# A change to a kernel

A Trainium2 kernel in raw Bass. Each change is traced through the code before it is run; then its result is given, and at the end why.

## The inputs

From the reference program:

~~~python
kernel_name = 'mk_xattn_ffn_d2_seqx_r4_43a457'
~~~

The reference program's inputs, by name, type and shape:

~~~text
x: float32 [16, 256, 256]
ctx_1024: float32 [16, 256, 256]
L0_xattn_igate_w: float32 [8, 768]
L0_xattn_igate_b: float32 [8]
L0_xattn_fgate_w: float32 [8, 768]
L0_xattn_fgate_b: float32 [8]
L0_xattn_ln_scale: float32 [256]
L0_ffn_gate_w: float32 [16, 256]
L0_ffn_Wg: float32 [16, 512, 256]
L0_ffn_Wu: float32 [16, 512, 256]
L0_ffn_Wd: float32 [16, 256, 512]
L0_ffn_Ws_g: float32 [512, 256]
L0_ffn_Ws_u: float32 [512, 256]
L0_ffn_Ws_d: float32 [256, 512]
L1_ffn_Wg: float32 [256, 8]
L1_ffn_bg: float32 [8]
L1_ffn_W1: float32 [8, 256, 1024]
L1_ffn_b1: float32 [8, 1024]
L1_ffn_W2: float32 [8, 1024, 256]
L1_ffn_b2: float32 [8, 256]
L1_ffn_gamma: float32 [256]
L1_ffn_beta: float32 [256]
~~~

## The kernel

This version passes the check below. Parts that the changes do not touch are left out, as marked.

~~~python
import numpy as np
import concourse.bass as bass
from concourse import mybir
from contextlib import ExitStack
FP = mybir.dt.float32
BF = mybir.dt.bfloat16
U32 = mybir.dt.uint32
I32 = mybir.dt.int32
FR = mybir.dt.float32r
ALU = mybir.AluOpType
ACT = mybir.ActivationFunctionType
AX = mybir.AxisListType
B, S, D, NH = 16, 256, 256, 8
# ... lines 14 to 23 left out
class Sig:
    def __init__(self, sem):
        self.sem, self.n, self.end, self.at = sem, 0, 0, {}
    def up(self, *key, by=1):
        self.n += by
        self.at[key] = self.n
        return self.sem, by
    def of(self, *key):
        if not self.end:
            return self.sem, 1
        return self.sem, self.at[key]
    def all(self):
        return self.sem, self.end or 1
class Bank:
    def __init__(self, t):
        self.t, self.until = t, None
    def take(self, sig, *key):
        was, self.until = self.until, (sig, key)
        return was[0].of(*was[1]) if was else None
class Turns:
    def __init__(self, banks):
        self.banks, self.i, self.got = banks, -1, {}
    def take(self, use, sig, *key):
        self.i = (self.i + 1) % len(self.banks)
        bank = self.banks[self.i]
        self.got[use] = bank.t
        return bank.t, bank.take(sig, *key)
    def of(self, *use):
        return self.got.get(use, self.banks[0].t)
# ... lines 53 to 59 left out
def build(nc, A, out):
    ctx = ExitStack()
    with ctx:
# ... lines 63 to 78 left out
        quad = ctx.enter_context(nc.psum_tensor("quad", [128, 4, 512], FP))
        banks = [Bank(quad[:, i, :]) for i in range(4)]
        banks += [Bank(ctx.enter_context(nc.psum_tensor(f"pb{i}", [128, 512], FP))) for i in range(4, 8)]
# ... lines 82 to 85 left out
        class Mem:
            def __init__(self):
                self.st = ExitStack()
            def sb(self, name, shape, dt=FP):
                return self.st.enter_context(nc.sbuf_tensor(name, shape, dt))
# ... lines 91 to 108 left out
        const_g = sig("const_pool")
        stage_done = sig("stage_done")
        M1 = Mem()
        gw0 = M1.sb("gw0", [128, 2, 6, 8])
        gw = M1.sb("gw", [128, 2, 4, 32])
        gb = M1.sb("gb", [128, 2])
        lns = M1.sb("lns", [128, D])
        rw = M1.sb("rw", [128, 2, E0])
        rth = M1.sb("rth", [128, 2, E0], FR)
        rtl = M1.sb("rtl", [128, 2, E0], FR)
        wsh = M1.sb("wsh", [128, 3, 1024], FR)
        wsl = M1.sb("wsl", [128, 3, 1024], FR)
# ... lines 121 to 124 left out
        cb = M1.ring("cb", 2, [128, 2, D])
        cT = M1.ring("cT", 8, [128, 2, S])
        qT = M1.ring("qT", 8, [128, 2, S])
        qsm = M1.ring("qsm", 2, [128, 2, 16])
        tsm = M1.ring("tsm", 2, [128, 2, 2, 16])
        Hh = M1.ring("hTh", 2, [128, 2, 512], FR)
        Hl = M1.ring("hTl", 2, [128, 2, 512], FR)
        x1 = M1.ring("x1", 6, [128, 2, D])
        MB = M1.ring("MB", 2, [128, NH, S])
        Dm = M1.ring("Dm", 2, [128, 2, NH, 128])
        V = M1.ring("V1", 2, [128, 2, NH, 33])
        wV = M1.ring("wV", 2, [128, NH, 33])
        KV = M1.ring("KV", 2, [128, 2, 4, 33])
# ... lines 138 to 147 left out
        gf = M1.sb("gf", [128, 512])
# ... lines 149 to 157 left out
        small_ld, ws_ld, rw_ld = sig("small_loaded"), sig("shared_w_loaded"), sig("router_w_loaded")
# ... lines 159 to 166 left out
        pe_prep, pe_att = sig("pe_prep"), sig("pe_attend")
        pe_tail, pe_ffn = sig("pe_tail"), sig("pe_shared")
        v_w, a_w = sig("dve_weights"), sig("act_weights")
        v_prep, v_att, v_tail = sig("dve_prep"), sig("dve_attend"), sig("dve_tail")
        v_ffn, v_rt = sig("dve_shared"), sig("dve_route")
        a_prep, a_att, a_tail = sig("act_prep"), sig("act_attend"), sig("act_tail")
# ... lines 173 to 191 stand in the diff
            pe.wait_ge(*const_g.of("stri"))
            def q_transposed(b):
                bank, was = misc.take(("q", b), a_prep, "qT", b)
# ... lines 195 to 202 left out
            def gates(g):
                bank, was = misc.take(("gate", g), v_prep, "rows", g)
# ... lines 205 to 219 left out
            def gate_cols(g):
# ... lines 221 to 229 left out
            def scores(b):
                if b:
                    pe.wait_ge(*a_att.of("O", b - 1))
                    pe.wait_ge(*v_att.of("Oa", b - 1))
                pe.wait_ge(*a_prep.of("qT", b))
                for c in range(2):
                    for k in range(2):
                        s0 = 256 * c + 128 * k
                        for r in range(4):
                            hs = slice(32 * r, 32 * r + 32)
# ... lines 240 to 270 stand in the diff
                if was:
                    pe.wait_ge(*was)
                pe.wait_ge(*v_tail.of(b, "Ht"))
# ... lines 274 to 278 left out
            def router(b):
                bank, was = misc.take(("lg", b), a_tail, "lg", b)
                if was:
                    pe.wait_ge(*was)
                if b == 0:
                    pe.wait_ge(*v_w.of("router"))
                pe.wait_ge(*v_tail.of(b, "Hl"))
                p = b // 2 % 2
                for c in range(2):
                    ts = slice(256 * (b % 2) + 128 * c, 256 * (b % 2) + 128 * c + 128)
                    n = 0
                    for a_, b_ in ((Hh, rth), (Hl, rth), (Hh, rtl)):
                        for k in range(2):
# ... lines 292 to 312 stand in the diff
                    pe.wait_ge(*was)
                if tt == 0:
                    pe.wait_ge(*g_ffn.of("hl", p, 3))
                n = 0
                for f in range(4):
                    for a_, b_ in ((hhs, wsh), (hhs, wsl), (hls, wsh)):
# ... lines 319 to 321 left out
                ins.then_inc(*pe_ffn.up("dn", p, tt))
            def scores_transposed(r):
                bank, was = misc.take(("sc", r), a_rt, "sc", r)
# ... lines 325 to 330 left out
            def picks_transposed(r):
                bank, was = misc.take(("ix", r), v_rt, "idx", r)
                if was:
                    pe.wait_ge(*was)
# ... lines 335 to 388 stand in the diff
            v.memset(epsc[:, :], R32 * 1e-6).then_inc(*v_w.up("eps"))
            def norm_x(b):
                s = qsm[b % 2]
# ... lines 392 to 401 left out
            def norm_q(b):
# ... lines 403 to 407 left out
            def forget_1(g):
# ... lines 409 to 413 left out
                v.scalar_tensor_tensor(out=r_e[:, :], in0=r_z[:, :], scalar=-1.0, in1=r_z[:, :],
                                       op0=ALU.mult, op1=ALU.min).then_inc(*v_prep.up("e", g))
            def forget_2(g):
                v.wait_ge(*a_prep.of("ln", g))
                v.scalar_tensor_tensor(out=r_z[:, :], in0=r_z[:, :], scalar=0.0, in1=r_l[:, :],
                                       op0=ALU.min, op1=ALU.subtract).then_inc(*v_prep.up("z", g))
                v.wait_ge(*v_prep.of("z", g))
                v.tensor_tensor_scan(r_cs[:, :], ones[:, 0:256], r_z[:, :], 0.0, ALU.mult, ALU.add).then_inc(*v_prep.up("cs", g))
                v.wait_ge(*v_prep.of("cs", g))
                v.tensor_tensor(r_a[:, :], r_ig[:, :], r_cs[:, :], ALU.subtract).then_inc(*v_prep.up("a", g))
                v.wait_ge(*v_prep.of("a", g))
                v.tensor_tensor_scan(r_M[:, :], r_a[:, :], r_a[:, :], -3.0e38, ALU.max, ALU.max).then_inc(*v_prep.up("M", g))
# ... lines 426 to 447 stand in the diff
                v.tensor_tensor(o, o, quad[:, 1, 0:264].rearrange("p (h d) -> p h d", h=8), ALU.add).then_inc(*v_att.up("Oa", b))
            def tail_heads(b):
                o, n_, s = Oo[b % 2], nn[b % 2], tsm[b % 2]
                v.wait_ge(*a_att.of("O", b))
                v.wait_ge(*v_att.of("Oa", b))
                v.scalar_tensor_tensor(out=n_[:, 0, :, :], in0=o[:, :, :, 32], scalar=-1.0, in1=o[:, :, :, 32],
                                       op0=ALU.mult, op1=ALU.max).then_inc(*v_tail.up(b, "abs"))
                v.wait_ge(*v_tail.of(b, "abs"))
                v.scalar_tensor_tensor(out=n_[:, 1, :, :], in0=n_[:, 0, :, :], scalar=R32 * 1e-6, in1=cols[b // 4 % 2][:, 2:4, heads(b)],
                                       op0=ALU.add, op1=ALU.max).then_inc(*v_tail.up(b, "max"))
                v.wait_ge(*v_tail.of(b, "max"))
                v.reciprocal(n_[:, 0, :, :], n_[:, 1, :, :]).then_inc(*v_tail.up(b, "rec"))
                v.wait_ge(*v_tail.of(b, "rec"))
# ... lines 461 to 479 left out
            def tail_residual(b):
# ... lines 481 to 496 left out
            def tail_norm(b):
# ... lines 498 to 505 left out
            def split_h(b):
                v.wait_ge(*a_tail.of("Hh", b))
                ts = slice(256 * (b % 2), 256 * (b % 2) + 256)
                v.tensor_tensor(Hl[b // 2 % 2][:, :, ts], misc.of("H", b)[:, :].rearrange("p (k t) -> p k t", k=2),
                                Hh[b // 2 % 2][:, :, ts], ALU.subtract).then_inc(*v_tail.up(b, "Hl"))
            def gate_up(p, f):
# ... lines 512 to 515 left out
                v.tensor_tensor(gf[:, :], gs[f % 2][:, :], banks[5].t[:, :], ALU.mult).then_inc(*v_ffn.up("gf", p, f))
            def add_down(p, tt):
# ... lines 518 to 522 left out
            def route_max(r):
# ... lines 524 to 528 left out
            def route_prob(r):
# ... lines 530 to 536 left out
            def route_pick(r, rounds=range(4)):
# ... lines 538 to 546 left out
            def route_rounds(r, rounds):
                for rd in rounds:
# ... lines 549 to 557 left out
                    else:
                        v.tensor_scalar(ixf[:, :], ix[:, :], bof[:, 0:1], None, ALU.add).then_inc(*v_rt.up("ixf", r))
            def route_lists(r):
                v.wait_ge(*pe_tail.of("ix", r))
                bank = misc.of("ix", r)
                for bl in range(8):
                    jj, bg = bl % 4, 2 * r + bl // 4
                    ps = slice(32 * jj, 32 * jj + 32)
# ... lines 566 to 650 stand in the diff
            def q_copy(b):
                a.wait_ge(*pe_prep.of("q", b))
                if b >= 8:
                    a.wait_ge(*pe_att.of("qKV", b - 8))
                a.copy(qT[b % 8][:, :, :], misc.of("q", b)[:, :].rearrange("p (k t) -> p k t", k=2)).then_inc(*a_prep.up("qT", b))
            def forget_log(g):
                a.wait_ge(*v_prep.of("e", g))
                a.activation(r_l[:, :], r_e[:, :], ACT.Exp).then_inc(*a_prep.up("exp", g))
                a.wait_ge(*a_prep.of("exp", g))
                a.activation(r_l[:, :], r_l[:, :], ACT.Ln, bias=ones[:, 0:1]).then_inc(*a_prep.up("ln", g))
            def forget_exp(g):
                a.wait_ge(*v_prep.of("t", g))
                a.activation(r_ee[:, :], r_t[:, :], ACT.Exp, scale=-1.0)
                a.activation(r_wf[:, 0:128], r_a[:, 0:128], ACT.Exp, bias=r_nM[:, 127:128])
                a.activation(r_wf[:, 128:256], r_nM[:, 128:256], ACT.Exp, bias=r_M[:, 127:128]).then_inc(*a_prep.up("wf", g))
            def cols_copy(g):
# ... lines 667 to 678 left out
            def v_copy(b):
# ... lines 680 to 685 left out
            def decay(b, c):
# ... lines 687 to 699 left out
            def o_copy(b):
                a.wait_ge(*pe_att.of("CV", b, 0))
                if b >= 2:
                    a.wait_ge(*v_tail.of(b - 2, "h"))
                a.copy(Oo[b % 2][:, 0, :, :], quad[:, 0, 0:264].rearrange("p (h d) -> p h d", h=8)).then_inc(*a_att.up("O", b))
            def h_copy(b):
# ... lines 706 to 711 left out
            def logits(b):
                a.wait_ge(*pe_tail.of("lg", b))
                a.copy(lgt[b // 8][:, :, b % 8, :], misc.of("lg", b)[:, 0:2 * E0].rearrange("p (c e) -> p c e", c=2)
                       ).then_inc(*a_tail.up("lg", b))
            def gelu(p, f):
                a.wait_ge(*pe_ffn.of("up", p, f, 0))
                if p or f >= 2:
                    a.wait_ge(*v_ffn.of("gf", *((p, f - 2) if f >= 2 else (p - 1, f + 2))))
                a.activation(gs[f % 2][:, :], banks[4].t[:, :], ACT.Gelu).then_inc(*a_ffn.up("gelu", p, f))
            def h_round(p, f):
                a.wait_ge(*v_ffn.of("gf", p, f))
                if f == 0 and p:
                    a.wait_ge(*pe_ffn.of("dn", p - 1, 3))
                a.copy(hhs[:, f, :], gf[:, :]).then_inc(*a_ffn.up("hh", p, f))
            def route_exp(r):
                l3 = lgt[r][:, :, :, :].rearrange("p c b e -> p (c b) e")
                a.wait_ge(*v_rt.of("sub", r))
                a.activation(l3, l3, ACT.Exp).then_inc(*a_rt.up("exp", r))
            def route_scores(r):
                a.wait_ge(*pe_tail.of("sc", r))
# ... lines 732 to 796 stand in the diff
            g.memset(gw[:, :, :, :], 0.0).then_inc(*const_g.up("gb0"))
            g.memset(ones[:, :], 1.0)
            g.memset(mhalf[:, :], -0.5).then_inc(*const_g.up("ones"))
            g.iota(pint[:, 0:1], [[0, 1]], base=0, channel_multiplier=1).then_inc(*const_g.up("pint"))
            for b in range(2):
                ins = g.memset(V[b][:, :, :, 32:33], 1.0)
            ins.then_inc(*const_g.up("V1"))
            g.wait_ge(*const_g.of("ones"))
            g.affine_select(out=ident[:, :], in_=ident[:, :], compare_op=ALU.not_equal, fill=1.0,
                            base=0, pattern=[[-1, 128]], channel_multiplier=1).then_inc(*const_g.up("id"))
            g.affine_select(out=hm4[:, :], in_=ones[:, 0:4], compare_op=ALU.is_ge, fill=0.0,
                            base=0, pattern=[[-32, 4]], channel_multiplier=1).then_inc(*const_g.up("hm0"))
# ... lines 809 to 820 left out
            def norm_x(b):
                g.wait_ge(*v_prep.of("ag", b))
                rsqrt(qsm[b % 2][:, :, :], g_prep, "r", b)
            def weigh_v(b):
# ... lines 825 to 828 left out
                g.tensor_tensor(wV[b % 2][:, :, :], V[b % 2][:, 0, :, :],
                                cols[b // 4 % 2][:, 4, heads(b)].unsqueeze(2).to_broadcast([128, 8, 33]), ALU.mult).then_inc(*g_att.up("wV", b))
            def causal(b, c):
# ... lines 832 to 834 left out
                g.affine_select(out=m, in_=m, compare_op=ALU.is_ge, fill=-1e30, base=0,
                                pattern=[[0, NH], [1, 128]], channel_multiplier=-1).then_inc(*g_att.up("M", b, c))
            def tail_h(b):
                g.wait_ge(*v_tail.of(b, "ha"))
                rsqrt(tsm[b % 2][:, 0, :, :], g_tail, "h", b)
            def tail_x(b):
                g.wait_ge(*v_tail.of(b, "xa"))
                rsqrt(tsm[b % 2][:, 1, :, :], g_tail, "x", b)
# ... lines 843 to 877 stand in the diff
                    sp.wait_ge(*pe_prep.of("q", b - 4))
                sp.dma_start(xp[b % 4][:, :, :], by_chunk(A["x"][rows(b), :])).then_inc(*xp_ld[b % 4].up(b, by=16))
            def ctxT_in(b):
                if b >= 8:
                    sp.wait_ge(*pe_att.of("S", b - 8))
                sp.dma_start(cT[b % 8][:, :, :], A["ctxT"][:, rows(b)].rearrange("(k p) t -> p k t", p=128)
                             ).then_inc(*cT_ld[b % 8].up(b, by=16))
            def ctx_in(b):
                if b >= 2:
                    sp.wait_ge(*pe_att.of("KV", b - 2))
                sp.dma_start(cb[b % 2][:, :, :], by_chunk(A["ctx"][rows(b), :])).then_inc(*cb_ld[b % 2].up(b, by=16))
            def residual_in(b):
                if b >= 2:
                    sp.wait_ge(*v_tail.of(b - 2, "x1"))
                sp.dma_start(xr[b % 2][:, :, :], by_chunk(A["x"][rows(b), :])).then_inc(*xr_ld[b % 2].up(b, by=16))
# ... lines 893 to 896 left out
            def max_in(b):
# ... lines 898 to 901 left out
                sp.dma_start(MB[b % 2][:, :, :].rearrange("p h t -> p (h t)"),
                             to_all(dM[b].rearrange("h t -> (h t)"), NH * S)).then_inc(*MB_ld[b % 2].up(b, by=16))
            def h_out(b):
                sp.wait_ge(*v_tail.of(b, "Ht"))
                sp.dma_start(by_chunk(dH[rows(b), :]), Ht[b % 2][:, :, :]).then_inc(*H_st[b % 2].up(b, by=16))
            for b in range(4):
                x_in(b)
            for t, w in enumerate((A["igate_w"], A["fgate_w"])):
                sp.dma_start(gw0[:, t, :, :], w.rearrange("k p h -> p k h")).then_inc(*small_ld.up("w", t, by=16))
            for b in range(2):
                ctxT_in(b)
            sp.wait_ge(*const_g.of("gb0"))
            for t, w in enumerate((A["igate_b"], A["fgate_b"])):
                for j in range(4):
# ... lines 916 to 954 stand in the diff
        M3 = Mem()
        W1 = M3.sb("W1", [128, E1, 2, H1])
# ... lines 957 to 976 left out
        def pe_stage2(pe):
# ... lines 978 to 1001 left out
            def down(x, tt):
# ... lines 1003 to 1027 left out
        def dve_stage2(v):
# ... lines 1029 to 1037 left out
            def gate_up(x, f):
                v.wait_ge(*a_ex.of("gelu", x, f))
                v.wait_ge(*pe_ex.of("up", x, f, 1))
                v.tensor_tensor(egf[f % 2][:, :], eg[f % 2][:, :], banks[2 + f % 2].t[:, :], ALU.mult).then_inc(*v_ex.up("gf", x, f))
# ... lines 1042 to 1060 left out
        def act_stage2(a):
# ... lines 1062 to 1073 left out
            def gelu(x, f):
                a.wait_ge(*pe_ex.of("up", x, f, 0))
                if x or f >= 2:
                    a.wait_ge(*v_ex.of("gf", *((x, f - 2) if f >= 2 else (x - 1, f + 2))))
                a.activation(eg[f % 2][:, :], banks[f % 2].t[:, :], ACT.Gelu).then_inc(*a_ex.up("gelu", x, f))
# ... lines 1079 to 1181 left out
        before = M4.sb("before", [128, NT + 1, 8])
# ... lines 1183 to 1204 left out
        def pe_stage3(pe):
# ... lines 1206 to 1238 left out
            def logits(j):
# ... lines 1240 to 1516 left out
        def sp_stage3(sp):
            def ctxT_in(j):
                if j >= 2:
                    sp.wait_ge(*pe_l1.of("S", 2 * j - 3))
                sp.dma_start(c3T[j % 2][:, :, :], A["ctxT"][:, pair_rows(j)].rearrange("(k p) t -> p k t", p=128)).then_inc(*ct_ld[j % 2].up(j, by=16))
# ... lines 1522 to 1939 left out
~~~

## The check

Each version is built for the chip and then run in the instruction-level simulator with its race detector on. The run must end, and the outputs must be finite and agree with the reference within bounds. A version can fail by a data race, a semaphore race, a deadlock, NaN or inf, wrong values, a read of memory that it has not written, or a refusal by the build. The simulator fills memory that was never written with NaN and refuses most reads of bytes that still belong to an earlier tile. The race detector takes semaphore waits and drains, with what follows from them, as order. Queue order serves between TensorE's matmuls and transposes, except in the row-tile case below; on another engine it does not order a compute instruction's write after an earlier compute instruction's read, whatever the distance. It also counts as data races, when nothing orders them, two engines on one PSUM bank and 32-partition quadrant, reads included; two matmuls from different row tiles of one tiling mode into one bank and quadrant; and two Pool instructions in which different Q7 cores both read or both write the same 16 partitions, the cores being counted from each operand's start partition. A wait on an engine's compute instruction covers its earlier compute instructions. Most reads of SBUF or PSUM bytes last written under another tensor's name are refused, padding included.

## Change 1, to the kernel above

~~~diff
--- before.py
+++ after.py
@@ -173,19 +173,11 @@
         a_ffn, a_rt = sig("act_shared"), sig("act_route")
         g_prep, g_att, g_tail, g_ffn = sig("pool_prep"), sig("pool_attend"), sig("pool_tail"), sig("pool_shared")
         misc = in_turn(banks[6:8])
-        CYCLES = range(-3, 10)
-        def pair(c):
-            return (2 * c, 2 * c + 1) if 0 <= c <= 7 else ()
-        def to_prep(c):
-            return (2 * c + 6, 2 * c + 7) if 0 <= 2 * c + 6 < B else ()
-        def to_gate(c):
-            return (c + 2) // 2 if c % 2 == 0 and 0 <= (c + 2) // 2 < 4 else None
-        def group_of(c):
-            return (c + 1) // 2 if c % 2 and 0 <= (c + 1) // 2 < 4 else None
-        def ffn(c):
-            return c - 2 if 0 <= c - 2 <= 7 else None
-        def routed(c):
-            return {4: 0, 8: 1}.get(c)
+        STEPS1 = range(-7, 20)
+        def seq(b):
+            return b if 0 <= b < B else None
+        def pair_of(p):
+            return p if 0 <= p < B // 2 else None
         def heads(b):
             return slice(32 * (b % 4), 32 * (b % 4) + 8)
         def pe_stage1(pe):
@@ -240,31 +232,23 @@
                             ins = pe.matmul(quad[:, r, s0:s0 + 128], cT[b % 8][hs, k, 128 * c:128 * c + 128],
                                             qT[b % 8][hs, k, 128 * c:128 * c + 128], start=True, stop=True)
                 ins.then_inc(*pe_att.up("S", b))
-            def values(b):
-                for c in range(2):
-                    for k in range(2):
-                        if c == 0:
-                            pe.wait_ge(*v_att.of("C", b, 1, 1))
-                        for hd in range(4):
-                            h = 4 * k + hd
-                            ins = pe.matmul(quad[:, c, 33 * h:33 * h + 33], Dm[b % 2][:, c, h, :], V[b % 2][:, c, h, :], start=True, stop=True)
-                    ins.then_inc(*pe_att.up("CV", b, c))
+            def values(b, c):
+                if c == 0:
+                    pe.wait_ge(*v_att.of("C", b, 1, 1))
+                    pe.wait_ge(*a_att.of("V", b))
+                for h in range(NH):
+                    ins = pe.matmul(quad[:, c, 33 * h:33 * h + 33], Dm[b % 2][:, c, h, :], V[b % 2][:, c, h, :], start=True, stop=True)
+                ins.then_inc(*pe_att.up("CV", b, c))
             def state(b):
-                bank, was = misc.take(("KV", b), v_att, "KV", b)
-                if was:
-                    pe.wait_ge(*was)
                 pe.wait_ge(*g_att.of("wV", b))
                 for k in range(2):
-                    ins = pe.matmul(bank[:, 132 * k:132 * k + 132], cb[b % 2][:, 0, 128 * k:128 * k + 128],
+                    ins = pe.matmul(quad[:, 2, 132 * k:132 * k + 132], cb[b % 2][:, 0, 128 * k:128 * k + 128],
                                     wV[b % 2][:, 4 * k:4 * k + 4, :], start=True, stop=True)
                 ins.then_inc(*pe_att.up("KV", b))
             def from_state(b):
-                bank, was = misc.take(("qKV", b), v_att, "O", b)
-                if was:
-                    pe.wait_ge(*was)
                 pe.wait_ge(*v_att.of("KV", b))
                 for k in range(2):
-                    ins = pe.matmul(bank[:, 132 * k:132 * k + 132], qT[b % 8][:, k, 128:256], KV[b % 2][:, k, :, :], start=True, stop=True)
+                    ins = pe.matmul(quad[:, 3, 132 * k:132 * k + 132], qT[b % 8][:, k, 128:256], KV[b % 2][:, k, :, :], start=True, stop=True)
                 ins.then_inc(*pe_att.up("qKV", b))
             def h_transposed(b):
                 bank, was = misc.take(("H", b), v_tail, b, "Hl")
@@ -292,21 +276,20 @@
                             ins = pe.matmul(bank[:, E0 * c:E0 * c + E0], a_[p][:, k, ts], b_[:, k, :], start=n == 0, stop=n == 5)
                             n += 1
                 ins.then_inc(*pe_tail.up("lg", b))
-            def up(p, f):
-                for m in range(2):
-                    if p or f:
-                        pe.wait_ge(*(a_ffn.of("gelu", *prev(p, f)) if m == 0 else v_ffn.of("gf", *prev(p, f))))
-                    if f == 0 and m == 0:
-                        pe.wait_ge(*v_tail.of(2 * p + 1, "Hl"))
-                        if p == 0:
-                            pe.wait_ge(*v_w.of("ws", 2))
-                    n = 0
-                    for w, x in ((wsh, Hh), (wsh, Hl), (wsl, Hh)):
-                        for k in range(2):
-                            ins = pe.matmul(banks[4 + m].t[:, :], w[:, m, 512 * k + 128 * f:512 * k + 128 * f + 128],
-                                            x[p % 2][:, k, :], start=n == 0, stop=n == 5)
-                            n += 1
-                    ins.then_inc(*pe_ffn.up("up", p, f, m))
+            def up(p, f, m):
+                if p or f:
+                    pe.wait_ge(*(a_ffn.of("gelu", *prev(p, f)) if m == 0 else v_ffn.of("gf", *prev(p, f))))
+                if f == 0 and m == 0:
+                    pe.wait_ge(*v_tail.of(2 * p + 1, "Hl"))
+                    if p == 0:
+                        pe.wait_ge(*v_w.of("ws", 2))
+                n = 0
+                for w, x in ((wsh, Hh), (wsh, Hl), (wsl, Hh)):
+                    for k in range(2):
+                        ins = pe.matmul(banks[4 + m].t[:, :], w[:, m, 512 * k + 128 * f:512 * k + 128 * f + 128],
+                                        x[p % 2][:, k, :], start=n == 0, stop=n == 5)
+                        n += 1
+                ins.then_inc(*pe_ffn.up("up", p, f, m))
             def down(p, tt):
                 bank, was = misc.take(("dn", p, tt), v_ffn, "ys", p, tt)
                 if was:
@@ -335,54 +318,78 @@
                 pe.wait_ge(*v_rt.of("ixf", r))
                 pe.transpose(bank[0:32, 0:128], ixf[:, :], ident[:, :])
                 pe.transpose(bank[0:32, 128:256], vals[:, :], ident[:, :]).then_inc(*pe_tail.up("ix", r))
-            for c in CYCLES:
-                bs, ps, late, g, p = pair(c), to_prep(c), pair(c - 1), group_of(c), ffn(c)
-                for i in range(2):
-                    if bs:
-                        scores(bs[i])
-                    if i == 1 and late:
-                        router(late[1])
-                    if i == 1 and routed(c - 2) is not None and bs:
-                        picks_transposed(routed(c - 2))
-                    if bs:
-                        state(bs[i])
-                    if p is not None and (c, i) != (9, 0):
-                        up(p, 2 * i)
-                    if bs:
-                        values(bs[i])
-                    if i == 0 and late:
-                        h_transposed(late[1])
-                    if bs:
-                        from_state(bs[i])
+            for s in STEPS1:
+                x, y, z, q = seq(s), seq(s - 1), seq(s - 2), seq(s + 7)
+                p, p1 = pair_of(s // 2 - 2), pair_of(s // 2 - 1)
+                if x is not None:
+                    scores(x)
+                if s % 2 == 0:
                     if p is not None:
-                        up(p, 2 * i + 1)
-                if g is not None and not bs:
-                    gate_cols(g)
-                if ps:
-                    q_transposed(ps[0])
-                if bs:
-                    h_transposed(bs[0])
-                if ps:
-                    q_transposed(ps[1])
-                if g is not None and bs:
-                    gate_cols(g)
-                if c == 8:
-                    scores_transposed(1)
-                    up(7, 0)
-                if c == 9:
-                    picks_transposed(1)
-                if p is not None:
-                    down(p, 0)
-                if bs:
-                    router(bs[0])
-                if p is not None:
-                    down(p, 1)
-                    down(p, 2)
-                    down(p, 3)
-                if c == 4:
-                    scores_transposed(0)
-                if to_gate(c) is not None:
-                    gates(to_gate(c))
+                        up(p, 2, 0)
+                    if z is not None:
+                        router(z)
+                    if p is not None:
+                        up(p, 2, 1)
+                    if x is not None:
+                        values(x, 0)
+                    if p is not None:
+                        up(p, 3, 0)
+                    if x is not None:
+                        state(x)
+                    if y is not None:
+                        h_transposed(y)
+                    if x is not None:
+                        values(x, 1)
+                    if p is not None:
+                        up(p, 3, 1)
+                    if q is not None:
+                        q_transposed(q)
+                    if x is not None:
+                        from_state(x)
+                    if s == 10:
+                        scores_transposed(0)
+                    if s == 16:
+                        router(15)
+                    if s == 18:
+                        picks_transposed(1)
+                    if p1 is not None:
+                        up(p1, 0, 0)
+                    if s % 4 == 0 and 0 <= s // 4 + 1 < 4:
+                        gates(s // 4 + 1)
+                else:
+                    if p is not None:
+                        down(p, 0)
+                    if z is not None and z != 15:
+                        router(z)
+                    if p is not None:
+                        down(p, 1)
+                    if x is not None:
+                        values(x, 0)
+                    if p is not None:
+                        down(p, 2)
+                    if x is not None:
+                        state(x)
+                        values(x, 1)
+                    if p is not None:
+                        down(p, 3)
+                    if x is not None:
+                        from_state(x)
+                    if p1 is not None:
+                        up(p1, 0, 1)
+                    if y is not None:
+                        h_transposed(y)
+                    if p1 is not None:
+                        up(p1, 1, 0)
+                    if s == 17:
+                        scores_transposed(1)
+                    if s == 13:
+                        picks_transposed(0)
+                    if q is not None:
+                        q_transposed(q)
+                    if s % 4 == 1 and 0 <= (s + 3) // 4 < 4:
+                        gate_cols((s + 3) // 4)
+                    if p1 is not None:
+                        up(p1, 1, 1)
         def prev(p, f):
             return (p, f - 1) if f else (p - 1, 3)
         def dve_stage1(v):
@@ -426,22 +433,22 @@
                 v.wait_ge(*v_prep.of("M", g))
                 v.tensor_scalar(r_nM[:, :], r_M[:, :], -1.0, None, ALU.mult).then_inc(*v_prep.up("nM", g))
                 v.tensor_tensor(r_t[:, :], r_cs[:, :], r_M[:, :], ALU.add).then_inc(*v_prep.up("t", g))
-            def weigh_scores(b):
-                v.wait_ge(*pe_att.of("S", b))
-                for c in range(2):
-                    v.wait_ge(*a_att.of("D", b, c))
-                    for k in range(2):
-                        s0 = 256 * c + 128 * k
-                        d = Dm[b % 2][:, c, 4 * k:4 * k + 4, :]
-                        v.tensor_tensor(d, quad[:, :, s0:s0 + 128], d, ALU.mult).then_inc(*v_att.up("C", b, c, k))
+            def weigh_scores(b, c):
+                if c == 0:
+                    v.wait_ge(*pe_att.of("S", b))
+                v.wait_ge(*a_att.of("D", b, c))
+                for k in range(2):
+                    s0 = 256 * c + 128 * k
+                    d = Dm[b % 2][:, c, 4 * k:4 * k + 4, :]
+                    v.tensor_tensor(d, quad[:, :, s0:s0 + 128], d, ALU.mult).then_inc(*v_att.up("C", b, c, k))
             def mask_state(b):
                 v.wait_ge(*pe_att.of("KV", b))
-                v.tensor_tensor(KV[b % 2][:, :, :, :], misc.of("KV", b)[:, 0:264].rearrange("p (k h d) -> p k h d", k=2, h=4),
+                v.tensor_tensor(KV[b % 2][:, :, :, :], quad[:, 2, 0:264].rearrange("p (k h d) -> p k h d", k=2, h=4),
                                 hm4[:, :].unsqueeze(1).unsqueeze(3).to_broadcast([128, 2, 4, 33]), ALU.mult).then_inc(*v_att.up("KV", b))
             def add_state(b):
                 v.wait_ge(*pe_att.of("qKV", b))
                 o = Oo[b % 2][:, 1, :, :]
-                v.tensor_tensor(o, misc.of("qKV", b)[:, 0:264].rearrange("p (h d) -> p h d", h=8),
+                v.tensor_tensor(o, quad[:, 3, 0:264].rearrange("p (h d) -> p h d", h=8),
                                 cols[b // 4 % 2][:, 5, heads(b)].unsqueeze(2).to_broadcast([128, 8, 33]), ALU.mult).then_inc(*v_att.up("O", b))
                 v.wait_ge(*v_att.of("O", b))
                 v.wait_ge(*pe_att.of("CV", b, 1))
@@ -566,85 +573,110 @@
                     v.tensor_copy(idxJ[ps, bg, :], bank[0:32, 16 * bl:16 * bl + 16])
                     ins = v.tensor_copy(wJ[ps, bg, :], bank[0:32, 128 + 16 * bl:128 + 16 * bl + 16])
                 ins.then_inc(*v_rt.up("idx", r))
-            for c in CYCLES:
-                bs, ps, late, g, p = pair(c), to_prep(c), pair(c - 1), group_of(c), ffn(c)
-                rt = routed(c)
-                if g is not None:
-                    forget_1(g)
-                if bs:
-                    weigh_scores(bs[0])
-                    mask_state(bs[0])
-                if g is not None:
-                    forget_2(g)
-                if p is not None:
-                    gate_up(p, 0)
-                for b in ps:
-                    norm_x(b)
-                if late:
-                    split_h(late[1])
-                if bs:
-                    add_state(bs[0])
-                for b in ps:
-                    norm_q(b)
-                if c == 9:
-                    route_pick(1, range(1))
-                if p is not None:
-                    gate_up(p, 1)
-                if c == 9:
-                    route_pick(1, range(1, 3))
-                if rt is not None:
-                    route_max(rt)
-                if routed(c - 2) is not None and bs:
-                    route_lists(routed(c - 2))
-                if bs:
-                    weigh_scores(bs[1])
-                    mask_state(bs[1])
-                    tail_heads(bs[0])
-                if p is not None:
-                    gate_up(p, 2)
-                if c == 9:
-                    route_pick(1, range(3, 4))
-                if bs:
-                    tail_residual(bs[0])
-                    add_state(bs[1])
-                    tail_norm(bs[0])
-                if p is not None:
-                    gate_up(p, 3)
-                if rt is not None:
-                    route_prob(rt)
-                if bs:
-                    tail_heads(bs[1])
-                    split_h(bs[0])
-                if p is not None and c < 9:
-                    add_down(p, 0)
-                if bs:
-                    tail_residual(bs[1])
-                if p is not None and c < 9:
-                    add_down(p, 1)
-                if bs:
-                    tail_norm(bs[1])
-                if p is not None and c < 9:
-                    add_down(p, 2)
-                    add_down(p, 3)
-                if routed(c - 1) is not None and bs:
-                    route_pick(routed(c - 1))
-                if c == 9:
-                    route_lists(1)
-                    for tt in range(4):
-                        add_down(7, tt)
-                if c == -3:
-                    v.wait_ge(*small_ld.all())
-                    v.wait_ge(*const_g.of("gb0"))
-                    v.tensor_copy(gw[:, :, 0:2, 0:8], gw0[:, :, 0:2, :])
-                    v.tensor_tensor(gw[:, :, 2:4, 0:8], gw0[:, :, 2:4, :], gw0[:, :, 4:6, :], ALU.add).then_inc(*v_w.up("gates"))
-                    v.wait_ge(*rw_ld.all())
-                    v.tensor_copy(rth[:, :, :], rw[:, :, :]).then_inc(*v_w.up("rth"))
-                    v.wait_ge(*v_w.of("rth"))
-                    v.tensor_tensor(rtl[:, :, :], rw[:, :, :], rth[:, :, :], ALU.subtract).then_inc(*v_w.up("router"))
-                if c == -2:
-                    for m in range(3):
-                        v.wait_ge(*a_w.of("ws", m))
-                        v.tensor_tensor(wsl[:, m, :], ws_raw(m), wsh[:, m, :], ALU.subtract).then_inc(*v_w.up("ws", m))
+            def gate_weights():
+                v.wait_ge(*small_ld.all())
+                v.wait_ge(*const_g.of("gb0"))
+                v.tensor_copy(gw[:, :, 0:2, 0:8], gw0[:, :, 0:2, :])
+                v.tensor_tensor(gw[:, :, 2:4, 0:8], gw0[:, :, 2:4, :], gw0[:, :, 4:6, :], ALU.add).then_inc(*v_w.up("gates"))
+            def other_weights():
+                v.wait_ge(*rw_ld.all())
+                v.tensor_copy(rth[:, :, :], rw[:, :, :]).then_inc(*v_w.up("rth"))
+                v.wait_ge(*v_w.of("rth"))
+                v.tensor_tensor(rtl[:, :, :], rw[:, :, :], rth[:, :, :], ALU.subtract).then_inc(*v_w.up("router"))
+                for m in range(3):
+                    v.wait_ge(*a_w.of("ws", m))
+                    v.tensor_tensor(wsl[:, m, :], ws_raw(m), wsh[:, m, :], ALU.subtract).then_inc(*v_w.up("ws", m))
+            norm_x(0)
+            for s in STEPS1:
+                x, y, q, qn = seq(s), seq(s - 1), seq(s + 7), seq(s + 8)
+                p, p1 = pair_of(s // 2 - 2), pair_of(s // 2 - 1)
+                g = (s + 3) // 4 if s % 4 == 1 and 0 <= (s + 3) // 4 < 4 else None
+                if s % 2 == 0:
+                    if x is not None:
+                        weigh_scores(x, 0)
+                        weigh_scores(x, 1)
+                    if s == 10:
+                        route_max(0)
+                    if s == 12:
+                        route_rounds(0, range(2, 4))
+                    if s == 14:
+                        route_lists(0)
+                    if s == 18:
+                        route_pick(1, range(2))
+                    if y is not None:
+                        tail_residual(y)
+                    if p is not None:
+                        gate_up(p, 2)
+                    if s == 18:
+                        route_rounds(1, range(2, 4))
+                    if qn is not None:
+                        norm_x(qn)
+                    if y is not None:
+                        tail_norm(y)
+                    if x is not None:
+                        mask_state(x)
+                    if q is not None:
+                        norm_q(q)
+                    if y is not None:
+                        split_h(y)
+                    if s == 10:
+                        route_prob(0)
+                    if p is not None:
+                        gate_up(p, 3)
+                    if x is not None:
+                        add_state(x)
+                        tail_heads(x)
+                    if s == -6:
+                        gate_weights()
+                    if s == -4:
+                        other_weights()
+                else:
+                    if x is not None:
+                        weigh_scores(x, 0)
+                    if p is not None and s < 19:
+                        add_down(p, 0)
+                    if x is not None:
+                        weigh_scores(x, 1)
+                    if g is not None:
+                        forget_1(g)
+                    if s == 17:
+                        route_max(1)
+                    if y is not None:
+                        tail_residual(y)
+                    if p is not None and s < 19:
+                        add_down(p, 1)
+                    if g is not None:
+                        forget_2(g)
+                    if qn is not None:
+                        norm_x(qn)
+                    if x is not None:
+                        mask_state(x)
+                    if y is not None:
+                        tail_norm(y)
+                    if p is not None and s < 19:
+                        add_down(p, 2)
+                    if q is not None:
+                        norm_q(q)
+                    if s == 17:
+                        route_prob(1)
+                    if x is not None:
+                        add_state(x)
+                    if p is not None and s < 19:
+                        add_down(p, 3)
+                    if p1 is not None:
+                        gate_up(p1, 0)
+                    if s == 11:
+                        route_pick(0, range(2))
+                    if y is not None:
+                        split_h(y)
+                    if x is not None:
+                        tail_heads(x)
+                    if p1 is not None:
+                        gate_up(p1, 1)
+                    if s == 19:
+                        route_lists(1)
+                        for tt in range(4):
+                            add_down(7, tt)
         def ws_raw(m):
             return Dm[(1, 1, 0)[m]][:, (0, 1, 0)[m], :, :].rearrange("p h t -> p (h t)")
         def act_stage1(a):
@@ -732,65 +764,73 @@
                 if r:
                     a.wait_ge(*v_rt.of("ixf", r - 1))
                 a.copy(sc[0][:, :], misc.of("sc", r)[:, 0:256]).then_inc(*a_rt.up("sc", r))
-            for c in CYCLES:
-                bs, ps, late, g, p, nx = pair(c), to_prep(c), pair(c - 1), group_of(c), ffn(c), pair(c + 1)
-                rt = routed(c)
-                if g is not None:
-                    forget_log(g)
-                if p is not None:
-                    gelu(p, 0)
-                    h_round(p, 0)
-                if bs:
-                    o_copy(bs[0])
-                if late:
-                    h_copy(late[1])
-                if p is not None:
-                    gelu(p, 1)
-                    h_round(p, 1)
-                if late:
-                    logits(late[1])
-                if p is not None:
-                    gelu(p, 2)
-                if nx:
-                    v_copy(nx[0])
-                if p is not None:
-                    h_round(p, 2)
-                if bs:
-                    o_copy(bs[1])
-                if p is not None:
-                    gelu(p, 3)
-                    h_round(p, 3)
-                if g is not None:
-                    forget_exp(g)
-                if rt is not None:
-                    route_exp(rt)
-                if c == 8:
-                    route_scores(1)
-                if g is not None and not bs:
-                    cols_copy(g)
-                if ps:
-                    q_copy(ps[0])
-                if bs:
-                    h_copy(bs[0])
-                if ps:
-                    q_copy(ps[1])
-                if g is not None and bs:
-                    cols_copy(g)
-                if nx:
-                    v_copy(nx[1])
-                    decay(nx[0], 0)
-                if bs:
-                    logits(bs[0])
-                if nx:
-                    decay(nx[0], 1)
-                    decay(nx[1], 0)
-                    decay(nx[1], 1)
-                if c == 4:
-                    route_scores(0)
-                if c == -2:
-                    for m in range(3):
-                        a.wait_ge(*ws_ld.all())
-                        a.copy(wsh[:, m, :], ws_raw(m)).then_inc(*a_w.up("ws", m))
+            for s in STEPS1:
+                x, xn, y, z, q = seq(s), seq(s + 1), seq(s - 1), seq(s - 2), seq(s + 7)
+                p, p1 = pair_of(s // 2 - 2), pair_of(s // 2 - 1)
+                g = (s + 3) // 4 if s % 4 == 1 and 0 <= (s + 3) // 4 < 4 else None
+                if xn is not None:
+                    decay(xn, 0)
+                if s % 2 == 0:
+                    if p is not None:
+                        gelu(p, 2)
+                    if z is not None:
+                        logits(z)
+                    if s == 10:
+                        route_exp(0)
+                    if p is not None:
+                        h_round(p, 2)
+                    if x is not None:
+                        o_copy(x)
+                    if p is not None:
+                        gelu(p, 3)
+                    if y is not None:
+                        h_copy(y)
+                    if xn is not None:
+                        v_copy(xn)
+                    if q is not None:
+                        q_copy(q)
+                    if p is not None:
+                        h_round(p, 3)
+                    if s == 16:
+                        logits(15)
+                    if p1 is not None:
+                        gelu(p1, 0)
+                    if xn is not None:
+                        decay(xn, 1)
+                    if s == 10:
+                        route_scores(0)
+                    if s == -4:
+                        for m in range(3):
+                            a.wait_ge(*ws_ld.all())
+                            a.copy(wsh[:, m, :], ws_raw(m)).then_inc(*a_w.up("ws", m))
+                else:
+                    if z is not None and z != 15:
+                        logits(z)
+                    if g is not None:
+                        forget_log(g)
+                    if x is not None:
+                        o_copy(x)
+                    if xn is not None:
+                        decay(xn, 1)
+                        v_copy(xn)
+                    if s == 17:
+                        route_exp(1)
+                    if g is not None:
+                        forget_exp(g)
+                    if p1 is not None:
+                        h_round(p1, 0)
+                    if y is not None:
+                        h_copy(y)
+                    if p1 is not None:
+                        gelu(p1, 1)
+                    if s == 17:
+                        route_scores(1)
+                    if q is not None:
+                        q_copy(q)
+                    if g is not None:
+                        cols_copy(g)
+                    if p1 is not None:
+                        h_round(p1, 1)
         def pool_stage1(g):
             g.memset(ident[:, :], 0.0).then_inc(*const_g.up("id0"))
             g.memset(gb[:, :], 0.0)
@@ -843,35 +883,38 @@
             def split_up(p, f):
                 g.wait_ge(*a_ffn.of("hh", p, f))
                 g.tensor_tensor(hls[:, f, :], gf[:, :], hhs[:, f, :], ALU.subtract).then_inc(*g_ffn.up("hl", p, f))
-            for c in CYCLES:
-                bs, ps, p, nx = pair(c), to_prep(c), ffn(c), pair(c + 1)
-                if p is not None:
-                    split_up(p, 0)
-                for b in ps:
-                    norm_x(b)
-                if p is not None:
-                    split_up(p, 1)
-                if bs:
-                    tail_h(bs[0])
-                if p is not None:
-                    split_up(p, 2)
-                if bs:
-                    tail_x(bs[0])
-                if p is not None:
-                    split_up(p, 3)
-                if nx:
-                    causal(nx[0], 0)
-                    causal(nx[0], 1)
-                if bs:
-                    tail_h(bs[1])
-                if nx:
-                    weigh_v(nx[0])
-                    causal(nx[1], 0)
-                if bs:
-                    tail_x(bs[1])
-                if nx:
-                    causal(nx[1], 1)
-                    weigh_v(nx[1])
+            norm_x(0)
+            for s in STEPS1:
+                xn, xm, y, qn = seq(s + 1), seq(s + 2), seq(s - 1), seq(s + 8)
+                p, p1 = pair_of(s // 2 - 2), pair_of(s // 2 - 1)
+                if y is not None:
+                    tail_h(y)
+                if s % 2 == 0:
+                    if p is not None:
+                        split_up(p, 1)
+                        split_up(p, 2)
+                    if y is not None:
+                        tail_x(y)
+                    if qn is not None:
+                        norm_x(qn)
+                    if xm is not None:
+                        causal(xm, 0)
+                    if p is not None:
+                        split_up(p, 3)
+                    if xm is not None:
+                        causal(xm, 1)
+                else:
+                    if y is not None:
+                        tail_x(y)
+                    if qn is not None:
+                        norm_x(qn)
+                    if xm is not None:
+                        causal(xm, 0)
+                        causal(xm, 1)
+                    if p1 is not None:
+                        split_up(p1, 0)
+                if xn is not None:
+                    weigh_v(xn)
         def sp_stage1(sp):
             def x_in(b):
                 if b >= 4:
@@ -916,39 +959,34 @@
                     sp.dma_start(gb[32 * j:32 * j + 8, t:t + 1], w.rearrange("(n a) -> n a", a=1)).then_inc(*small_ld.up("b", t, j, by=16))
             sp.dma_start(lns[:, :], to_all(A["ln_scale"], D)).then_inc(*small_ld.up("ln", by=16))
             sp.dma_start(rw[:, :, :], A["gate_w"].rearrange("(k p) e -> p k e", p=128)).then_inc(*rw_ld.up("rw", by=16))
-            for c in CYCLES:
-                bs, nx, g, p = pair(c), pair(c + 1), group_of(c), ffn(c)
-                if c == -3:
-                    for b in (2, 3):
+            for s in STEPS1:
+                y, p = seq(s - 1), pair_of(s // 2 - 2)
+                g = (s + 3) // 4 if s % 4 == 1 and 0 <= (s + 3) // 4 < 4 else None
+                if s == -7:
+                    for b in range(2, 5):
                         ctxT_in(b)
                     for m, (w, k) in enumerate((("Ws_g", 2), ("Ws_u", 2), ("Ws_d", 4))):
                         sp.dma_start(ws_raw(m).rearrange("p (k f) -> p k f", k=k),
                                      A[w].rearrange("(k p) f -> p k f", p=128)).then_inc(*ws_ld.up(m, by=16))
-                if nx:
-                    ctx_in(nx[0])
                 if g is not None:
                     max_out(g)
-                if nx:
-                    max_in(nx[0])
-                    max_in(nx[1])
-                if c > -3:
-                    for b in to_prep(c + 1):
-                        ctxT_in(b)
-                        x_in(b)
-                if nx:
-                    ctx_in(nx[1])
-                if bs:
-                    h_out(bs[0])
-                if nx:
-                    residual_in(nx[0])
-                    residual_in(nx[1])
-                if p is not None:
+                if seq(s + 2) is not None:
+                    max_in(s + 2)
+                if seq(s + 1) is not None:
+                    ctx_in(s + 1)
+                if seq(s) is not None:
+                    residual_in(s)
+                if s > -4 and seq(s + 8) is not None:
+                    ctxT_in(s + 8)
+                if 4 <= s + 10 < B:
+                    x_in(s + 10)
+                if y is not None:
+                    h_out(y)
+                if s % 2 and p is not None:
                     for tt in range(4):
                         r0 = 512 * p + 128 * tt
                         sp.wait_ge(*v_ffn.of("ys", p, tt))
                         sp.dma_start(dACC[r0:r0 + 128, :], ys[tt % 2][:, :]).then_inc(*acc_st[tt % 2].up(p, tt, by=16))
-                if bs:
-                    h_out(bs[1])
             for s in (*acc_st, *H_st):
                 sp.wait_ge(*s.all())
         M1.st.close()
~~~

### Trace

1. The hunks, in order.
- Helpers: `CYCLES`, `pair`, `to_prep` and the rest become `STEPS1 = range(-7, 20)`, `seq`, `pair_of`.
- PE: `values` is split by c and gains a wait on `a_att.of("V", b)`. `state` and `from_state` move from `misc` to quad banks 2 and 3. `up` is split by m. The loop goes one block per step.
- DVE: `weigh_scores` is split by c, `mask_state` and `add_state` read quad 2 and 3, the weight work becomes two helpers, and the loop is new.
- ACT, Pool, SP: new loops over the same helpers.

2. Quad banks 2 and 3 first. `scores(b)` writes all four banks, and `weigh_scores(b, 1)` reads all four. Can `state(b)` write bank 2 while DVE still reads scores? In both parities PE runs `values(x, 0)` before `state(x)`, and it waits on `v_att.of("C", b, 1, 1)`, DVE's last score read. This closes bank 2, and bank 3 too.

3. Bank reuse at the next block. `scores(b)` waits on `a_att.of("O", b - 1)` and `v_att.of("Oa", b - 1)`. The ACT read is bank 0. The DVE reads are bank 2 (`mask_state`), bank 3 (`add_state`, "O") and bank 1 ("Oa", the last). A wait on Oa covers the earlier ones. In between, `o_copy` reads bank 0 while PE writes 1, 2 and 3, and `from_state` writes bank 3 after `v_att.of("KV", b)` while DVE has read bank 2. No bank is shared, so no collision as the Trainium skill's PSUM page defines it. The matmuls here each use `start=True, stop=True`, so clearing bits in a bank loses no partial sum.

4. V. Formerly V(b) was copied before `decay(b, 0)`, so C covered it. Now `decay(xn, 0)` leads the step, and in odd steps `decay(xn, 1)` also precedes `v_copy(xn)`. Does `values` read V early? The added wait `a.V` closes it. The body of `v_copy` is left out; whether the key is named so is not shown. For reuse of the slot, `state` still precedes `values(x, 1)` in both parities, so CV(b,1) still implies wV(b) was done.

5. cb and KV. `ctx_in(s+1)` waits on KV(s-1). State waits on wV, which reads the copied V, so both readers of cb are done. KV[b%2] is rewritten after pe KV(b), which is later on PE than `from_state(b-2)`.

6. Start by hand. Before the loop DVE and Pool do `norm_x(0)`. s=-7: DVE `norm_x(1)`, `norm_q(0)`; PE `q_transposed(0)`; ACT `q_copy(0)`. s=-6: `norm_x(2)` reuses qsm[0] directly after `norm_q(0)`, with only the hidden lines of `norm_x` between. Is there a write after read? The printed code does not show which columns are written first or whether a wait leads. This stays a small open risk, not a finding.

7. Inputs. Blocks 0..3 of x are loaded, then `x_in(4)` at s=-6 waits on q(0), from s=-7. cT: 0, 1, then 2..4, then `ctxT_in(5)` at s=-3, 6 at -2, 7 at -1. `gates(0)` at s=-4 needs 0..3; `gates(1)` at s=0 needs 4..7. Block 8 at s=0 waits on S(0), which opens PE's step 0. All are issued in time.

8. Gates. `gate_weights` runs at s=-6 before `gates(0)` at -4. `q_transposed(3)` at s=-4 precedes `gates(0)`. `forget` and `cols_copy(0)` run at s=-3; `max_in(0)` at -2 follows `max_out(0)` at -3; `causal(0)` is at -2, `decay(0)` at -1. The raw weights in Dm are consumed at s=-4 on ACT and DVE; ACT's `forget_exp(0)` at -3 waits on a later DVE instruction, so `decay(0, 0)` at -1 is ordered after them.

9. Slots of Hh/Hl. Block 2P is written at step 2P+1, and the old pair P-2 is last read by `up(P-2, 3, 1)` at step 2P. PE transposes 2P after that, and `h_copy` reads that transpose. Pair P is first read by `up(P, 0, 0)` at the end of step 2P+2, after `v_tail.of(2 * p + 1, "Hl")`, from `split_h(y)` in that step.

10. Deadlock in an odd middle step, s=5 (x=5, y=4, z=3, p=0, g=2). `misc` turns after `gates(2)` on bank A: down0 B, router(3) A, down1 B, down2 A, down3 B, h(4) A, q(12) B, cols A and B. Router waits on rows(2) by `forget_1(2)`; DVE has before it only scores(5) and `add_down(0, 0)`, which needs down0, already issued. down1 needs ys0. down3 needs ys1, reached after `tail_residual(4)`. `from_state` needs `mask_state(5)`, after `forget_2`; ACT's `forget_log` follows `decay(6, 0)` and `logits(3)`. h(4) needs ys2 and `tail_norm(4)`, before `add_down(2)`. q(12) needs ys3, before `gate_up(1, 0)`, whose `up(1, 0, 1)` follows `from_state`. No cycle.

11. An even step, s=10 (p=3, p1=4). up(3,2,0) waits on gelu(3,1), from s=9. h(9) waits on `tail_norm(9)`, after `gate_up(3, 2)`, which needs up(3,2,1), issued earlier. `mask_state(10)` needs KV, issued before. `from_state` then gives `add_state`. `route_max(0)` needs logits up to block 7, copied at s=9; `route_exp(0)` precedes ACT's `h_round(3, 2)`. `route_prob(0)` precedes `gate_up(3, 3)`, and `scores_transposed(0)` follows. Everything advances.

12. Routing and end. Picks(0) at s=13 follows rounds 0..1 at 11 and 2..3 at 12; its bank is wanted by h(13) at s=14, and `route_lists(0)` precedes `tail_residual(13)` on DVE. Block 15: split, router and logits all at s=16, `route_max(1)` at 17. At s=17 down0..3 take A, B, A, B and scores A; picks(1) B at 18; s=19 down0 A waits on sc(1), down1 B waits on idx(1), and DVE runs `route_lists(1)` before `add_down(7, 0)`. It ends.

13. SP in odd steps: `h_out(y)` waits on Ht(y), before `add_down(2)` on DVE, so the ys0 store is issued in time for ys[0] to be reused. `residual_in(s)` waits on x1(s-2), made at step s-1.

14. Weighing: the riskiest new access is `state` writing quad bank 2, closed by `v_att.of("C", b, 1, 1)` in `values(b, 0)`. The remaining doubt is in left-out bodies (`norm_x`, `v_copy`, `decay`) that may have leaned on the old order; if one did, a data race would come first. The printed lines support a pass.

Verdict before the run: it passes the check (chance of passing: 76 in 100).

### Result

The version passed the check. It also gave the right result on a Trainium2 chip.

## Why change 1 passed

A near version failed with a data race:

~~~text
RaceCondition: Single-core race (core 0)
READ(V10) without proper synchronization with prior op WRITE(V10) which is Activation instruction #34, but this READ is only synchronized with Activation instructions through #33.
Prior Instruction I-14576 : ACT TensorCopy wait:S[const_pool]>=5 out=[dt.float32@V10_set:[[528, 128], [33, 16], [1, 32]]] in=[dt.float32@cb0_set:[[512, 128], [1, 512]]]  update:S[act_attend]++1
[cut]
~~~

From that version to this one:

~~~diff
--- before.py
+++ after.py
@@ -236,4 +236,5 @@
                 if c == 0:
                     pe.wait_ge(*v_att.of("C", b, 1, 1))
+                    pe.wait_ge(*a_att.of("V", b))
                 for h in range(NH):
                     ins = pe.matmul(quad[:, c, 33 * h:33 * h + 33], Dm[b % 2][:, c, h, :], V[b % 2][:, c, h, :], start=True, stop=True)
@@ -359,6 +360,4 @@
                     if p is not None:
                         down(p, 0)
-                    if s == 13:
-                        picks_transposed(0)
                     if z is not None and z != 15:
                         router(z)
@@ -384,4 +383,6 @@
                     if s == 17:
                         scores_transposed(1)
+                    if s == 13:
+                        picks_transposed(0)
                     if q is not None:
                         q_transposed(q)
@@ -599,4 +600,6 @@
                     if s == 12:
                         route_rounds(0, range(2, 4))
+                    if s == 14:
+                        route_lists(0)
                     if s == 18:
                         route_pick(1, range(2))
@@ -665,6 +668,4 @@
                     if s == 11:
                         route_pick(0, range(2))
-                    if s == 13:
-                        route_lists(0)
                     if y is not None:
                         split_h(y)
~~~

The easiest place to break was the read of `V[b % 2]` in `values`. Before the change ACT ran `v_copy(nx[0])` ahead of `decay(nx[0], 0)`, so `v_att.of("C", b, 1, 1)`, which follows `a_att.of("D", b, c)`, also covered the copy. In the new odd steps ACT runs `decay(xn, 0)`, `decay(xn, 1)`, then `v_copy(xn)`, so for block 0 C reaches only the instruction before the copy. In even steps `v_copy(xn)` still precedes `decay(xn, 1)`, so odd blocks stay covered.

The near version lacked `pe.wait_ge(*a_att.of("V", b))`. Its message fits. The write is an ACT copy from `cb0` into `V10`, instruction #34, and the read is synchronized only through #33. That is likely `v_copy(0)`, one place after the last decay instruction. The reader is not named; likely it is the matmul of `values(0, 0)`, which runs before `state(0)` and its `g_att.of("wV", b)`. The added wait orders the copy for both halves, since c == 0 runs first on PE. The rule is the check's: a wait on an engine's compute instruction covers its earlier compute instructions, not later ones.

Quad banks 2 and 3 are kept by the same C wait, and then by "O" and "Oa" before the next `scores`. The near diff also moves `picks_transposed(0)` and `route_lists(0)`; the printed message says nothing about that placement.

The trace in hindsight. Step 4 decided it: it saw `decay(xn, 1)` ahead of `v_copy(xn)` in odd steps and closed the read with the added V wait. Steps 2 and 3 closed the bank moves. One detail of step 9 is false: `up(P, 0, 0)` is not the first reader of pair P, since `split_h(2P)` reads `Hh` at step 2P+1 and `router(2P)` reads block 2P earlier in step 2P+2, behind its own wait `v_tail.of(b, "Hl")`; the conclusion stands. Step 14 ranks the quad bank 2 write as the riskiest access, while the near run failed on V. Step 6 left open the reuse of `qsm` by `norm_x(2)`, step 4 the body of `v_copy`, and step 14 the bodies of `norm_x`, `v_copy` and `decay`; the pass shows that the checker finds no race there. Steps 8 and 10 lean on partly unprinted bodies of `forget_1`, `gates` and `gate_cols`.

To carry over. When a reordering moves a copy behind the instruction whose semaphore used to cover it, check each reader of the copied buffer, in every parity of the loop, for a wait that reaches the copy itself.
